# Softmax denominators in the attention phase: earlier group schedule, last key tile summed on the tensor engine, and the order of the sync queue within a head

A Trainium2 kernel in raw Bass, reviewed for correctness before it was run.

## The reference

~~~python
import numpy as np
import jax
import jax.numpy as jnp
def _softmax(x, axis=-1):
    return jax.nn.softmax(x, axis=axis)
def _gelu(x):
    return jax.nn.gelu(x, approximate=True)
def _silu(x):
    return jax.nn.silu(x)
def _sigmoid(x):
    return jax.nn.sigmoid(x)
def _layernorm(x, axis=-1, eps=1e-05):
    m = jnp.mean(x, axis=axis, keepdims=True)
    v = jnp.var(x, axis=axis, keepdims=True)
    return (x - m) / jnp.sqrt(v + eps)
def _scatter_add(tgt, idx, src, axis=0):
    return tgt.at[idx].add(src)
def _segment_sum(src, seg, n):
    return jax.ops.segment_sum(src, seg, n)
kernel_name = 'mk_decoder_preln_d1_seqx_r2_9cd521'
def setup_inputs(seed: int=0):
    np.random.seed(seed)
    _w = jnp.asarray
    def _rec_inputs():
        import jax
        import jax.numpy as jnp
        _rk = jax.random.key(seed)
        x = 7.22e-05 + 1 * jax.random.normal(jax.random.fold_in(_rk, 1), (2, 2048, 512), jnp.float32)
        _lenS = 2048 - jax.random.randint(jax.random.fold_in(_rk, 7), (2,), 0, max(1, 2048 // 4) + 1, jnp.int32)
        _lenS2 = 77 - jax.random.randint(jax.random.fold_in(_rk, 8), (2,), 0, max(1, 77 // 4) + 1, jnp.int32)
        _ctx_1024P = jax.random.normal(jax.random.fold_in(_rk, 11), (2, 16, 512), jnp.float32)
        _ctx_1024c = jax.random.dirichlet(jax.random.fold_in(_rk, 511), 0.3 * jnp.ones((16,), jnp.float32), (2, 77))
        _ctx_1024t = jnp.einsum('bsk,bkd->bsd', _ctx_1024c, _ctx_1024P)
        _ctx_1024t = _ctx_1024t * jax.lax.rsqrt(jnp.mean(jnp.square(_ctx_1024t)) + 1e-12) * 0.953939
        ctx_1024 = 4.13588e-05 + 0.999923 * (_ctx_1024t + 0.3 * jax.random.normal(jax.random.fold_in(_rk, 611), (2, 77, 512), jnp.float32))
        _validS = jnp.arange(2048)[None, :] < _lenS[:, None]
        _validS2 = jnp.arange(77)[None, :] < _lenS2[:, None]
        _causal = jnp.tril(jnp.ones((2048, 2048), dtype=bool))
        mask_BxS2_ik0 = jnp.where(jnp.broadcast_to(_validS2[:, :], (2, 77)), 0, 1).astype(jnp.int32)
        return (x, ctx_1024, mask_BxS2_ik0)
    x, ctx_1024, mask_BxS2_ik0 = _rec_inputs()
    def _L0_attn_setup():
        import math
        import jax, jax.numpy as jnp
        import numpy as np
        H, DK = (16, 64)
        NUM_BUCKETS, MAX_DIST = (32, 128)
        def _relative_position_buckets(S):
            ctx = jnp.arange(S, dtype=jnp.int32)[:, None]
            mem = jnp.arange(S, dtype=jnp.int32)[None, :]
            rp = mem - ctx
            nb = NUM_BUCKETS // 2
            rb = (rp > 0).astype(jnp.int32) * nb
            n = jnp.abs(rp)
            max_exact = nb // 2
            is_small = n < max_exact
            large = max_exact + (jnp.log(jnp.maximum(n, 1).astype(jnp.float32) / max_exact) / math.log(MAX_DIST / max_exact) * (nb - max_exact)).astype(jnp.int32)
            large = jnp.minimum(large, nb - 1)
            return rb + jnp.where(is_small, n, large)
        key = jax.random.key(seed)
        ks = jax.random.split(key, 6)
        B, S, D = (4, 512, 512)
        inner = H * DK
        std = 0.02
        return {'hidden_states': jax.random.normal(ks[0], (B, S, D), jnp.float32), 'Wq': jax.random.normal(ks[1], (inner, D), jnp.float32) * std, 'Wk': jax.random.normal(ks[2], (inner, D), jnp.float32) * std, 'Wv': jax.random.normal(ks[3], (inner, D), jnp.float32) * std, 'Wo': jax.random.normal(ks[4], (D, inner), jnp.float32) * std, 'rel_bias': jax.random.normal(ks[5], (NUM_BUCKETS, H), jnp.float32) * std}
    _L0_attn_all = _L0_attn_setup()
    _L0_attn_in = {k: v for k, v in _L0_attn_all.items() if k in ('Wq', 'Wk', 'Wv', 'Wo', 'rel_bias')}
    del _L0_attn_all
    def _L0_xattn_setup():
        import jax, jax.numpy as jnp
        import numpy as np
        EMBED = 512
        HEADS = 16
        HEAD_DIM = EMBED // HEADS
        B, S = (4, 1024)
        key = jax.random.key(seed)
        ks = jax.random.split(key, 12)
        sc = 1.0 / np.sqrt(EMBED)
        inp = {'query': jax.random.normal(ks[0], (B, S, EMBED), jnp.float32), 'keys': jax.random.normal(ks[1], (B, S, EMBED), jnp.float32), 'values': jax.random.normal(ks[2], (B, S, EMBED), jnp.float32), 'mask': jax.random.randint(ks[3], (B, S), 0, 2, jnp.int32), 'Wq': jax.random.normal(ks[4], (EMBED, EMBED), jnp.float32) * sc, 'bq': jnp.zeros((EMBED,), jnp.float32), 'Wk': jax.random.normal(ks[5], (EMBED, EMBED), jnp.float32) * sc, 'bk': jnp.zeros((EMBED,), jnp.float32), 'Wv': jax.random.normal(ks[6], (EMBED, EMBED), jnp.float32) * sc, 'bv': jnp.zeros((EMBED,), jnp.float32), 'Wo': jax.random.normal(ks[7], (EMBED, EMBED), jnp.float32) * sc, 'bo': jnp.zeros((EMBED,), jnp.float32)}
        return inp
    _L0_xattn_all = _L0_xattn_setup()
    _L0_xattn_in = {k: v for k, v in _L0_xattn_all.items() if k in ('Wq', 'bq', 'Wk', 'bk', 'Wv', 'bv', 'Wo', 'bo')}
    del _L0_xattn_all
    def _L0_ffn_setup():
        import jax, jax.numpy as jnp
        import numpy as np
        from functools import partial
        DIM = 512
        LIGHT_HID = 256
        HEAVY_HID = 2048
        NUM_HEAVY = 512
        N_ITERS = 50
        K_ROUTE = 8.0
        EPS = 0.1
        def rms_norm(x, gamma):
            norm = jnp.linalg.norm(x, axis=-1, keepdims=True)
            normed = x / jnp.maximum(norm, 1e-12)
            return normed * x.shape[-1] ** 0.5 * gamma
        def ffn(x, gamma, w1, b1, w2, b2):
            h = rms_norm(x, gamma)
            h = jax.nn.gelu(h @ w1 + b1, approximate=False)
            return h @ w2 + b2
        def coor_descent_route(x, routing_token, num_tokens):
            s = jnp.einsum('bnd,d->bn', x, routing_token)
            constant = EPS * jnp.log(jnp.asarray(K_ROUTE, dtype=s.dtype))
            b0 = -jax.nn.relu(s)
            a0 = jnp.zeros((s.shape[0], 1), dtype=s.dtype)
            def step(carry, _):
                a_prev, b = carry
                a = constant - EPS * jax.nn.logsumexp((s + b) / EPS, axis=-1, keepdims=True)
                b = -jax.nn.relu(s + a)
                return ((a, b), None)
            (a, b), _ = jax.lax.scan(step, (a0, b0), None, length=N_ITERS)
            scores = jnp.exp((s + a + b) / EPS)
            sel_scores, sel_idx = jax.lax.top_k(scores, num_tokens)
            sel_scores = sel_scores + jax.lax.stop_gradient(1.0 - sel_scores)
            return (sel_scores, sel_idx)
        key = jax.random.key(seed)
        ks = jax.random.split(key, 12)
        def lin(k, fan_in, fan_out):
            lim = 1.0 / np.sqrt(fan_in)
            kw, kb = jax.random.split(k)
            w = jax.random.uniform(kw, (fan_in, fan_out), jnp.float32, -lim, lim)
            b = jax.random.uniform(kb, (fan_out,), jnp.float32, -lim, lim)
            return (w, b)
        x = jax.random.normal(ks[0], (4, 4096, DIM), jnp.float32)
        routing_token = jax.random.normal(ks[1], (DIM,), jnp.float32)
        gamma_light = jnp.ones((DIM,), jnp.float32)
        w1_l, b1_l = lin(ks[2], DIM, LIGHT_HID)
        w2_l, b2_l = lin(ks[3], LIGHT_HID, DIM)
        gamma_heavy = jnp.ones((DIM,), jnp.float32)
        w1_h, b1_h = lin(ks[4], DIM, HEAVY_HID)
        w2_h, b2_h = lin(ks[5], HEAVY_HID, DIM)
        return dict(x=x, routing_token=routing_token, gamma_light=gamma_light, w1_light=w1_l, b1_light=b1_l, w2_light=w2_l, b2_light=b2_l, gamma_heavy=gamma_heavy, w1_heavy=w1_h, b1_heavy=b1_h, w2_heavy=w2_h, b2_heavy=b2_h)
    _L0_ffn_all = _L0_ffn_setup()
    _L0_ffn_in = {k: v for k, v in _L0_ffn_all.items() if k in ('routing_token', 'gamma_light', 'w1_light', 'b1_light', 'w2_light', 'b2_light', 'gamma_heavy', 'w1_heavy', 'b1_heavy', 'w2_heavy', 'b2_heavy')}
    del _L0_ffn_all
    return {'x': x, 'ctx_1024': ctx_1024, 'mask_BxS2_ik0': mask_BxS2_ik0, 'L0_attn_Wq': _L0_attn_in['Wq'], 'L0_attn_Wk': _L0_attn_in['Wk'], 'L0_attn_Wv': _L0_attn_in['Wv'], 'L0_attn_Wo': _L0_attn_in['Wo'], 'L0_attn_rel_bias': _L0_attn_in['rel_bias'], 'L0_xattn_Wq': _L0_xattn_in['Wq'], 'L0_xattn_bq': _L0_xattn_in['bq'], 'L0_xattn_Wk': _L0_xattn_in['Wk'], 'L0_xattn_bk': _L0_xattn_in['bk'], 'L0_xattn_Wv': _L0_xattn_in['Wv'], 'L0_xattn_bv': _L0_xattn_in['bv'], 'L0_xattn_Wo': _L0_xattn_in['Wo'], 'L0_xattn_bo': _L0_xattn_in['bo'], 'L0_ffn_routing_token': _L0_ffn_in['routing_token'], 'L0_ffn_gamma_light': _L0_ffn_in['gamma_light'], 'L0_ffn_w1_light': _L0_ffn_in['w1_light'], 'L0_ffn_b1_light': _L0_ffn_in['b1_light'], 'L0_ffn_w2_light': _L0_ffn_in['w2_light'], 'L0_ffn_b2_light': _L0_ffn_in['b2_light'], 'L0_ffn_gamma_heavy': _L0_ffn_in['gamma_heavy'], 'L0_ffn_w1_heavy': _L0_ffn_in['w1_heavy'], 'L0_ffn_b1_heavy': _L0_ffn_in['b1_heavy'], 'L0_ffn_w2_heavy': _L0_ffn_in['w2_heavy'], 'L0_ffn_b2_heavy': _L0_ffn_in['b2_heavy']}
def reference(x, ctx_1024, mask_BxS2_ik0, L0_attn_Wq, L0_attn_Wk, L0_attn_Wv, L0_attn_Wo, L0_attn_rel_bias, L0_xattn_Wq, L0_xattn_bq, L0_xattn_Wk, L0_xattn_bk, L0_xattn_Wv, L0_xattn_bv, L0_xattn_Wo, L0_xattn_bo, L0_ffn_routing_token, L0_ffn_gamma_light, L0_ffn_w1_light, L0_ffn_b1_light, L0_ffn_w2_light, L0_ffn_b2_light, L0_ffn_gamma_heavy, L0_ffn_w1_heavy, L0_ffn_b1_heavy, L0_ffn_w2_heavy, L0_ffn_b2_heavy):
    import jax
    import jax.numpy as jnp
    def _L0_attn_ref(hidden_states, Wq, Wk, Wv, Wo, rel_bias):
        import math
        import jax, jax.numpy as jnp
        import numpy as np
        H, DK = (16, 64)
        NUM_BUCKETS, MAX_DIST = (32, 128)
        def _relative_position_buckets(S):
            ctx = jnp.arange(S, dtype=jnp.int32)[:, None]
            mem = jnp.arange(S, dtype=jnp.int32)[None, :]
            rp = mem - ctx
            nb = NUM_BUCKETS // 2
            rb = (rp > 0).astype(jnp.int32) * nb
            n = jnp.abs(rp)
            max_exact = nb // 2
            is_small = n < max_exact
            large = max_exact + (jnp.log(jnp.maximum(n, 1).astype(jnp.float32) / max_exact) / math.log(MAX_DIST / max_exact) * (nb - max_exact)).astype(jnp.int32)
            large = jnp.minimum(large, nb - 1)
            return rb + jnp.where(is_small, n, large)
        B, S, D = hidden_states.shape
        def proj(W):
            return (hidden_states @ W.T).reshape(B, S, H, DK).transpose(0, 2, 1, 3)
        q, k, v = (proj(Wq), proj(Wk), proj(Wv))
        scores = jnp.einsum('bhqd,bhkd->bhqk', q, k)
        bias = rel_bias[_relative_position_buckets(S)]
        scores = scores + bias.transpose(2, 0, 1)[None]
        attn = jax.nn.softmax(scores, axis=-1)
        ctx = jnp.einsum('bhqk,bhkd->bhqd', attn, v)
        ctx = ctx.transpose(0, 2, 1, 3).reshape(B, S, H * DK)
        return ctx @ Wo.T
    def _L0_xattn_ref(query, keys, values, mask, Wq, bq, Wk, bk, Wv, bv, Wo, bo):
        import jax, jax.numpy as jnp
        import numpy as np
        EMBED = 512
        HEADS = 16
        HEAD_DIM = EMBED // HEADS
        B, S = (4, 1024)
        N, Lq, _ = query.shape
        Lk = keys.shape[1]
        q = (query @ Wq.T + bq).reshape(N, Lq, HEADS, HEAD_DIM).transpose(0, 2, 1, 3)
        k = (keys @ Wk.T + bk).reshape(N, Lk, HEADS, HEAD_DIM).transpose(0, 2, 1, 3)
        v = (values @ Wv.T + bv).reshape(N, Lk, HEADS, HEAD_DIM).transpose(0, 2, 1, 3)
        energy = jnp.einsum('bhqd,bhkd->bhqk', q, k)
        energy = jnp.where(mask[:, None, None, :] == 0, jnp.float32(-1e+20), energy)
        attention = jax.nn.softmax(energy / np.sqrt(HEAD_DIM), axis=-1)
        out = jnp.einsum('bhqk,bhkd->bhqd', attention, v)
        out = out.transpose(0, 2, 1, 3).reshape(N, Lq, EMBED)
        return out @ Wo.T + bo
    def _L0_ffn_ref(x, routing_token, gamma_light, w1_light, b1_light, w2_light, b2_light, gamma_heavy, w1_heavy, b1_heavy, w2_heavy, b2_heavy):
        import jax, jax.numpy as jnp
        import numpy as np
        from functools import partial
        DIM = 512
        LIGHT_HID = 256
        HEAVY_HID = 2048
        NUM_HEAVY = 512
        N_ITERS = 50
        K_ROUTE = 8.0
        EPS = 0.1
        def rms_norm(x, gamma):
            norm = jnp.linalg.norm(x, axis=-1, keepdims=True)
            normed = x / jnp.maximum(norm, 1e-12)
            return normed * x.shape[-1] ** 0.5 * gamma
        def ffn(x, gamma, w1, b1, w2, b2):
            h = rms_norm(x, gamma)
            h = jax.nn.gelu(h @ w1 + b1, approximate=False)
            return h @ w2 + b2
        def coor_descent_route(x, routing_token, num_tokens):
            s = jnp.einsum('bnd,d->bn', x, routing_token)
            constant = EPS * jnp.log(jnp.asarray(K_ROUTE, dtype=s.dtype))
            b0 = -jax.nn.relu(s)
            a0 = jnp.zeros((s.shape[0], 1), dtype=s.dtype)
            def step(carry, _):
                a_prev, b = carry
                a = constant - EPS * jax.nn.logsumexp((s + b) / EPS, axis=-1, keepdims=True)
                b = -jax.nn.relu(s + a)
                return ((a, b), None)
            (a, b), _ = jax.lax.scan(step, (a0, b0), None, length=N_ITERS)
            scores = jnp.exp((s + a + b) / EPS)
            sel_scores, sel_idx = jax.lax.top_k(scores, num_tokens)
            sel_scores = sel_scores + jax.lax.stop_gradient(1.0 - sel_scores)
            return (sel_scores, sel_idx)
        bsz = x.shape[0]
        light_out = ffn(x, gamma_light, w1_light, b1_light, w2_light, b2_light)
        sel_scores, sel_idx = coor_descent_route(x, routing_token, NUM_HEAVY)
        batch_range = jnp.arange(bsz)[:, None]
        routed = x[batch_range, sel_idx]
        routed_out = ffn(routed, gamma_heavy, w1_heavy, b1_heavy, w2_heavy, b2_heavy)
        routed_out = routed_out * sel_scores[..., None]
        heavy_out = jnp.zeros_like(x).at[batch_range, sel_idx].set(routed_out)
        return light_out + heavy_out
    x = x + _L0_attn_ref(_layernorm(x, axis=-1), L0_attn_Wq, L0_attn_Wk, L0_attn_Wv, L0_attn_Wo, L0_attn_rel_bias)
    x = x + _L0_xattn_ref(_layernorm(x, axis=-1), ctx_1024, ctx_1024, mask_BxS2_ik0, L0_xattn_Wq, L0_xattn_bq, L0_xattn_Wk, L0_xattn_bk, L0_xattn_Wv, L0_xattn_bv, L0_xattn_Wo, L0_xattn_bo)
    x = x + _L0_ffn_ref(_layernorm(x, axis=-1), L0_ffn_routing_token, L0_ffn_gamma_light, L0_ffn_w1_light, L0_ffn_b1_light, L0_ffn_w2_light, L0_ffn_b2_light, L0_ffn_gamma_heavy, L0_ffn_w1_heavy, L0_ffn_b1_heavy, L0_ffn_w2_heavy, L0_ffn_b2_heavy)
    return x
_drawn_inputs = setup_inputs
def setup_inputs(seed=0):
    import zlib
    import numpy as np
    out = dict(_drawn_inputs(seed))
    spreads = {'L0_xattn_bq': (0.0, 0.1),
     'L0_xattn_bk': (0.0, 2.0),
     'L0_xattn_bv': (0.0, 0.1),
     'L0_xattn_bo': (0.0, 0.1),
     'L0_ffn_gamma_light': (1.0, 0.2),
     'L0_ffn_gamma_heavy': (1.0, 0.6)}
    factors = {'L0_attn_rel_bias': 64.0,
     'L0_ffn_b1_light': 7.587,
     'L0_ffn_b1_heavy': 8.0,
     'L0_ffn_b2_heavy': 8.0}
    for name, (base, spread) in spreads.items():
        noise = np.random.default_rng([zlib.crc32(name.encode()), seed]).standard_normal(out[name].shape)
        drawn = base * np.exp(spread * noise) if base else spread * noise
        out[name] = jnp.asarray(drawn.astype(out[name].dtype))
    for name, factor in factors.items():
        out[name] = (out[name] * factor).astype(out[name].dtype)
    return out
~~~

## The kernel before

This version passed the check below.

Parts that the change does not touch are left out, as marked.

~~~python
from contextlib import ExitStack
import concourse.bass as bass
from concourse import mybir
F32 = mybir.dt.float32
F32R = mybir.dt.float32r
I32 = mybir.dt.int32
U32 = mybir.dt.uint32
ALU = mybir.AluOpType
ACT = mybir.ActivationFunctionType
AX = mybir.AxisListType
P = 128
NB, S, D = 2, 2048, 512
H, DK = 16, 64
INNER = H * DK
KT = D // P
NT = S // P
BUCKETS, MAX_DIST = 32, 128
EPS = 1e-5
NH = NB * H
QW = 1024
QBLK = S // QW
STEPS = QBLK * NT
GROUPS = STEPS // 2
HALF_GROUPS = GROUPS // QBLK
NEAR = 3 * P
RT = 512
FAR_AFTER, FAR_BEFORE = BUCKETS // 2 - 1, BUCKETS - 1
PT_RING = 4
BLOCKS = S // 512
LOOKBACK = 2 * P
def near_columns(step):
    qb, kt = divmod(step, NT)
    first = (kt - 1) * P
    a = max(first, qb * QW, 0)
    b = min(first + NEAR, (qb + 1) * QW)
    return (a - qb * QW, b - qb * QW, a - first) if a < b else None
def segments(step):
    qb, kt = divmod(step, NT)
    near = near_columns(step)
    if near is None:
        return [(0, QW, "after" if kt * P < qb * QW else "before")]
    a, b, _ = near
    parts = [(0, a, "before"), (b, QW, "after"), (a, b, "near")]
    return [p for p in parts if p[0] < p[1]]
NEAR_STEPS = [s for s in range(STEPS) if near_columns(s)]
N_NEAR = len(NEAR_STEPS)
PROJ_GROUPS = {4 * tb + 1 + i: (tb, i) for tb in range(BLOCKS) for i in range(3)}
EVAC_GROUPS = {4 * tb + 3: tb for tb in range(BLOCKS)}
SPLIT_GROUPS = {4 * (tb + 1) % GROUPS: tb for tb in range(BLOCKS)}
FIRST_MAX, LAST_MAX = 3, 2
SUM_GROUPS = {12: 0, 4: 1}
RECIP_GROUPS = {13: 0, 5: 1}
CONTEXT_GROUPS = {14: 0, 6: 1}
PART = 2 * 512 // P
FILLS_MAX, FILLS_SCORE = 16 * 2 * BLOCKS, 16 * (3 * BLOCKS + 1)
def max_tile(g):
    if g <= LAST_MAX:
        return 0, NT - 1 - LAST_MAX + g
    return 1, g - FIRST_MAX
def attention(nc, io, scr):
    with ExitStack() as c:
        def sb(name, shape, dt=F32):
            return c.enter_context(nc.sbuf_tensor(name, shape, dt))
        def sem(name):
            return nc.alloc_semaphore(name)
        xn_hi = sb("xn_hi", [P, KT, S], F32R)
        xn_lo = sb("xn_lo", [P, KT, S], F32R)
        stacks = sb("stacks", [P, 2, 4, S], F32R)
        QA, KA, QB, KX = range(4)
        first_keys = sb("first_keys", [P, 2, LOOKBACK], F32R)
        c_q = sb("c_q", [P, S])
        c_k = sb("c_k", [P, S])
        c_d = sb("c_d", [P, LOOKBACK + S])
        v_head = sb("v_head", [P, 2, NT, DK])
        probs = sb("probs", [P, PT_RING, QW])
        acc = sb("acc", [P, QBLK, QW])
        near_bias = sb("near_bias", [P, 2, NEAR])
        near_s = sb("near_s", [P, 2, NEAR])
# ... lines 79 to 88 left out
        ident = sb("ident", [P, P])
        ones = sb("ones", [P, DK])
        maxes = sb("maxes", [P, NT, 2])
        max_q = sb("max_q", [P, NT])
# ... lines 93 to 102 left out
        rtab = c_d[0:H, RT:2 * RT]
        wv_in = probs[:, :, :].rearrange("p a (b n) -> p (a b) n", n=1024)
        wv_hi = stacks[:, 1, 0:2, :].rearrange("p a (b n) -> p (a b) n", n=1024)
        wv_lo = stacks[:, 0, 0:2, :].rearrange("p a (b n) -> p (a b) n", n=1024)
        ps = c.enter_context(nc.psum_tensor("ps", [P, 8, 512], F32))
        SC, PV, PB, MX = 0, 4, 5, 6
        names = """const_ready consts_in bias_table bias_mm bias_stored wv_in wv_hi wv_lo stat
            moment rstd1 rstd2 xn turned xhi xlo vps vout w_in w_hi w_split
            proj q_hi k_own k_hi q_lo step step_hi step_lo fill_max fill_score
            maxed max_done neg1 neg_ready neg_stored neg_in
            scored biased exped summed pved summ sum_out spread recip recip_stored recip_in
            ctx_raw ctx near_tab held ctx_stored zeros lead""".split()
        s = {n: sem("a_" + n) for n in names}
# ... lines 116 to 122 left out
        scr_ctx = scr["ctx"].rearrange("b h e s -> (b h) e s")
        def past(engine, name, value):
            if not isinstance(value, int) or value > 0:
                engine.wait_ge(name, value)
# ... lines 127 to 135 left out
        def parts(n):
            inside = not isinstance(n, int)
            carry = inside or n > 0
            own = inside or n >= 0
            nxt = inside or -1 <= n < NH - 1
            prep = inside or n < NH - 2
            return carry, own, nxt, prep
        def has_max(n, g):
            _, own, nxt, _ = parts(n)
            return own if g <= LAST_MAX else nxt
        @block.gpsimd
        def _(pool):
            pool.memset(ones[:], 1.0)
            pool.memset(expo[:], -0.5)
            pool.memset(ident[:], 0.0).then_inc(s["zeros"], 1)
# ... lines 151 to 154 left out
            for side in range(2):
                pool.memset(first_keys[0:1, side, :].bitcast(F32), 1.0)
            pool.affine_select(out=ident[:], in_=ident[:], compare_op=ALU.not_equal, fill=1.0, base=0,
                               pattern=[[-1, P]], channel_multiplier=1).then_inc(s["const_ready"], 1)
            with pool.Fori(0, NB) as b:
                for t in range(NT):
                    g = b * NT + t
                    pool.wait_ge(s["rstd1"], g + 1)
                    pool.tensor_tensor(rstd[:, t % 2, 1:2], rstd[:, t % 2, 0:1], expo[:], ALU.pow).then_inc(s["rstd2"], 1)
            def head(n, k, side):
                carry, own, nxt, prep = parts(n)
                if prep:
                    pool.wait_ge(s["w_hi"], n + 3)
                    pool.tensor_tensor(w_lo[:], w_in[:], w_hi[:].bitcast(F32), ALU.subtract).then_inc(s["w_split"], 1)
                if not own:
                    return
                for st in range(STEPS):
                    qb, kt = divmod(st, NT)
                    if kt == 0:
                        continue
                    pool.wait_ge(s["exped"], n * STEPS + st + 1)
                    pr = probs[:, st % PT_RING, :]
                    if kt == 1:
                        past(pool, s["sum_out"], 2 * n + qb - 1)
                        pool.tensor_tensor(acc[:, qb, :], probs[:, (st - 1) % PT_RING, :], pr, ALU.add).then_inc(s["summed"], 2)
                    else:
                        pool.wait_ge(s["summed"], n * STEPS + st)
                        pool.tensor_tensor(acc[:, qb, :], acc[:, qb, :], pr, ALU.add).then_inc(s["summed"], 1)
            heads(pool, head)
        @block.sync
        def _(sp):
            sp.dma_start(rb_in[:], io["rel_bias"]).then_inc(s["consts_in"], 16)
            sp.dma_start(bucket, io["bucket"]).then_inc(s["consts_in"], 16)
            sp.dma_start(rb_t[:], io["rel_bias_t"]).then_inc(s["consts_in"], 16)
            sp.dma_start(wv_in, io["wv"]).then_inc(s["wv_in"], 16)
            sp.dma_start(w_in[:], io["wqk"][0]).then_inc(s["w_in"], 16)
            for n in s["xn_stored"] + s["vstored"]:
                sp.sem_inc(n, 1)
            def store_rows(group):
                cols = slice(group * 512, (group + 1) * 512)
                sp.wait_ge(s["xlo"], group * 4 + 4)
                sp.dma_start(scr["xn"][0][:, :, cols], xn_hi[:, :, cols].bitcast(F32)).then_inc(s["xn_stored"][group], 16)
                sp.dma_start(scr["xn"][1][:, :, cols], xn_lo[:, :, cols].bitcast(F32)).then_inc(s["xn_stored"][group], 16)
            def norms(b, batch):
                for t in range(NT):
                    if b or t >= 2:
# ... lines 201 to 218 left out
            def guard(m, side, half):
                sp.wait_ge(s["neg_ready"], 2 * m + half + 1)
                sp.sem_inc(s["held"], 1)
                past(sp, s["neg_in"], 16 * (2 * m + half))
                sp.dma_start(scr["neg"][half].rearrange("(p t) -> p t", p=P), neg_max[:, half * 8:half * 8 + 8].bitcast(F32)).then_inc(s["neg_stored"], 16)
                sp.wait_ge(s["neg_stored"], 32 * m + 16 * half + 16)
                sp.dma_start(stacks[0:1, side, QB, half * QW:(half + 1) * QW].bitcast(F32).rearrange("o (t p) -> o t p", p=P),
                             scr["neg"][half].rearrange("(o p t) -> o t p", o=1, p=P), allow_slow_non_contiguous=True).then_inc(s["neg_in"], 16)
            def fill(m, side):
                past(sp, s["scored"], (m - 1) * STEPS)
                for tb in range(BLOCKS):
                    cols = slice(tb * 512, (tb + 1) * 512)
                    sp.wait_ge(s["k_hi"], 4 * m + tb + 1)
                    sp.wait_ge(s["step_lo"], 4 * m + tb + 1)
                    sp.dma_start(stacks[:, side, KX, cols].bitcast(F32), c_k[:, cols]).then_inc(s["fill_max"], 16)
                    sp.dma_start(stacks[:, side, QA, cols].bitcast(F32), c_q[:, cols]).then_inc(s["fill_max"], 16)
                for tb in range(BLOCKS):
                    cols = slice(tb * 512, (tb + 1) * 512)
                    own = slice(LOOKBACK + tb * 512, LOOKBACK + (tb + 1) * 512)
                    for half in range(2):
                        sp.dma_start(stacks[64 * half:64 * half + 64, side, KA, cols].bitcast(F32), c_d[0:64, own]).then_inc(s["fill_score"], 16)
                    sp.dma_start(stacks[64:128, side, QB, cols].bitcast(F32), c_q[0:64, cols]).then_inc(s["fill_score"], 16)
                sp.dma_start(first_keys[64:128, side, :].bitcast(F32), c_k[64:128, 0:LOOKBACK]).then_inc(s["fill_score"], 16)
            def divisors(n, qb):
                sp.wait_ge(s["sum_out"], 2 * n + qb + 1)
                for half in range(2):
                    rows = slice(64 * half, 64 * half + 64)
                    sp.dma_start(part[rows, :], sums[64 * half:64 * half + 1, :].rearrange("o (p c) -> o p c", c=PART)).then_inc(s["spread"], 16)
                sp.wait_ge(s["recip"], 2 * n + qb + 1)
                sp.sem_inc(s["held"], 1)
                past(sp, s["recip_in"], 64 * n + 32 * qb)
                sp.dma_start(scr["inv"][qb].rearrange("(p c) -> p c", c=PART), part_inv[:]).then_inc(s["recip_stored"], 16)
                sp.wait_ge(s["recip_stored"], 32 * n + 16 * qb + 16)
                for half in range(2):
                    sp.dma_start(sums[64 * half:64 * half + 64, :],
                                 scr["inv"][qb, half * 512:(half + 1) * 512].partition_broadcast(64)).then_inc(s["recip_in"], 16)
            def store_ctx(n, qb):
                sp.wait_ge(s["ctx"], 2 * n + qb + 1)
                for half in range(2):
                    q0 = qb * QW + half * 512
                    sp.dma_start(scr_ctx[n, :, q0:q0 + 512], ctx_out[64 * half:64 * half + 64, :]).then_inc(s["ctx_stored"], 16)
            def xn_block(tb, reload):
                if reload:
                    cols = slice(tb * 512, (tb + 1) * 512)
                    sp.wait_ge(s["proj"], 4 * H - BLOCKS + tb + 1)
                    sp.dma_start(xn_hi[:, :, cols].bitcast(F32), scr["xn"][0][:, :, cols]).then_inc(s["xn_ready"][tb], 16)
                    sp.dma_start(xn_lo[:, :, cols].bitcast(F32), scr["xn"][1][:, :, cols]).then_inc(s["xn_ready"][tb], 16)
                else:
                    sp.sem_inc(s["xn_ready"][tb], 32)
            def head(n, side, h_next=None, h_weights=None, reload=False):
                carry, own, nxt, prep = parts(n)
                if nxt:
                    fill(n + 1, 1 - side)
                    past(sp, s["pved"], n * STEPS)
                    sp.dma_start(v_head[:, 1 - side, :, :], scr_v[n + 1]).then_inc(s["v_in"][1 - side], 16)
                    sp.dma_start(near_bias[:, 1 - side, :], scr["near"][h_next]).then_inc(s["near_in"][1 - side], 16)
                    sp.dma_start(far_bias[:, 1 - side, :], scr["rconst"][h_next].partition_broadcast(P)).then_inc(s["far_in"][1 - side], 16)
                if h_weights is not None:
                    sp.wait_ge(s["w_split"], n + 3)
                    sp.dma_start(w_in[:], io["wqk"][h_weights]).then_inc(s["w_in"], 16)
                    xn_block(0, reload)
                if own:
                    guard(n, side, 1)
                if carry:
                    divisors(n - 1, 1)
                    store_ctx(n - 1, 1)
                if h_weights is not None:
                    xn_block(1, reload)
                if nxt:
                    guard(n + 1, 1 - side, 0)
                if h_weights is not None:
                    xn_block(2, reload)
                if own:
                    divisors(n, 0)
                    store_ctx(n, 0)
                if h_weights is not None:
                    xn_block(3, reload)
            head(-2, 0, None, 1)
            head(-1, 1, 0, 2)
            head(0, 0, 1, 3)
            with sp.Fori(0, H // 2 - 2) as j:
                n = j * 2 + 1
                head(n, 1, n + 1, n + 3)
                head(n + 1, 0, n + 2, n + 4)
            head(H - 3, 1, H - 2, 0, reload=True)
            head(H - 2, 0, H - 1, 1)
            head(H - 1, 1, 0, 2)
            with sp.Fori(0, H // 2 - 2) as j:
                n = j * 2 + H
                head(n, 0, j * 2 + 1, j * 2 + 3)
                head(n + 1, 1, j * 2 + 2, j * 2 + 4)
            head(NH - 4, 0, H - 3, H - 1)
            head(NH - 3, 1, H - 2)
            head(NH - 2, 0, H - 1)
            head(NH - 1, 1)
            divisors(NH - 1, 1)
            store_ctx(NH - 1, 1)
            sp.wait_ge(s["ctx_stored"], NH * QBLK * 32)
        @block.tensor
        def _(pe):
            pe.wait_ge(s["consts_in"], 48)
            pe.matmul(ps[0:H, MX, :], rb_in[:], bucket, start=True, stop=True).then_inc(s["bias_mm"], 1)
            pe.wait_ge(s["const_ready"], 1)
            w, xs = (w_hi, w_lo), (xn_hi, xn_lo)
            TERMS = [(k, i, j) for k in range(KT) for i, j in ((0, 0), (0, 1), (1, 0))]
            PIECE = len(TERMS) // 3
# ... lines 325 to 337 left out
                        pe.wait_ge(s["wv_lo"], 1)
                    for half in range(2):
                        v = 2 * t + half
                        if v >= 4:
                            pe.wait_ge(s["vout"], b * (2 * NT) + v - 3)
                        for at, (k, i, j) in enumerate(TERMS):
                            mm = pe.matmul(ps[:, 2 + v % 4, :], xs[i][:, k, t * P:(t + 1) * P],
                                           (wv_hi, wv_lo)[j][:, k, half * 512:(half + 1) * 512],
                                           start=at == 0, stop=at == len(TERMS) - 1)
                        mm.then_inc(s["vps"], 1)
                for t in range(NT + 1):
                    if t < NT:
                        turn(t)
                    if t >= 1:
                        values(t - 1)
            def project(m, tb, piece):
                if piece == 0:
                    past(pe, s["step_lo"], 4 * m + tb)
                    if tb == 1:
                        past(pe, s["sum_out"], 2 * (m - 2))
                    if tb == 3:
                        past(pe, s["sum_out"], 2 * (m - 2) + 1)
                    if tb == 0:
                        pe.wait_ge(s["w_split"], m + 1)
                    pe.wait_ge(s["xn_ready"][tb], (m + 1) * 32)
                for a in range(PIECE * piece, PIECE * (piece + 1)):
                    kk, wi, xi = TERMS[a]
                    mm = pe.matmul(ps[:, PB, :], w[wi][:, kk, :], xs[xi][:, kk, tb * 512:(tb + 1) * 512],
                                   start=a == 0, stop=a == len(TERMS) - 1)
                if piece == 2:
                    mm.then_inc(s["proj"], 1)
            def max_half(n, side, g, pair, i):
                late, qt = max_tile(g)
                m, mside = (n + 1, 1 - side) if late else (n, side)
                if i == 0:
                    if late and g == FIRST_MAX and pair == 0:
                        pe.wait_ge(s["fill_max"], FILLS_MAX * (m + 1))
                    past(pe, s["max_done"], NT * 2 * m + 2 * qt + pair)
                kc = 2 * pair + i
                mm = pe.matmul(ps[:, MX + i, :], stacks[0:64, mside, QA, qt * P:(qt + 1) * P],
                               stacks[0:64, mside, KX, kc * 512:(kc + 1) * 512], start=True, stop=True)
                if i == 1:
                    mm.then_inc(s["maxed"], 1)
            def score(side, st, half, kind):
                qb, kt = divmod(st, NT)
                keys = slice(kt * P, (kt + 1) * P)
                q = slice(qb * QW + half * 512, qb * QW + half * 512 + 512)
                out = ps[:, SC + 2 * (st % 2) + half, :]
                if kind == "first":
                    return pe.matmul(out, first_keys[:, side, keys], stacks[:, side, QB, q], start=True, stop=True)
                if kind == "high":
                    return pe.matmul(out, stacks[:, side, KA, keys], stacks[:, side, QA, q], start=False, stop=True, skip_group_check=True)
                return pe.matmul(out, stacks[64:128, side, KX, keys], stacks[64:128, side, QB, q], start=False, stop=True, skip_group_check=True)
            def row_tiles(n, side, g, which, own, base):
                for i in range(2):
# ... lines 393 to 395 left out
                        max_half(n, side, g, which, i)
                if base and which == 1:
                    mm.then_inc(s["scored"], 1)
            def value(n, k, side, st):
                qb, kt = divmod(st, NT)
                if st == 0:
                    pe.wait_ge(s["v_in"][side], k * 16 + 16)
                if kt == 0:
                    past(pe, s["ctx_raw"], 2 * n + qb)
                for half in range(2):
                    mm = pe.matmul(ps[64 * half:64 * half + 64, PV, :], v_head[:, side, kt, :],
                                   probs[:, st % PT_RING, half * 512:(half + 1) * 512],
                                   start=kt == 0, stop=kt == NT - 1)
                mm.then_inc(s["pved"], 1)
            def sum_of(n, qb, stepped):
                pe.wait_ge(s["step_lo"], stepped)
                past(pe, s["sum_out"], 2 * n + qb)
                pe.wait_ge(s["summed"], n * STEPS + NT * (qb + 1))
                pe.matmul(ps[0:64, PB, :], ones[:], acc[:, qb, 0:512], start=True, stop=True)
                pe.matmul(ps[64:128, PB, :], ones[:], acc[:, qb, 512:1024], start=True, stop=True).then_inc(s["summ"], 1)
            def head(n, k, side):
                carry, own, nxt, prep = parts(n)
                for g in range(GROUPS):
                    start = g % HALF_GROUPS == 0
                    if own:
                        past(pe, s["exped"], n * STEPS + 2 * g - 1)
                        if g == 0:
                            pe.wait_ge(s["fill_score"], FILLS_SCORE * (n + 1))
                        if start:
                            pe.wait_ge(s["neg_in"], 16 * (2 * n + g // HALF_GROUPS + 1))
                    row_tiles(n, side, g, 0, own, own and not start)
                    for which in range(2):
                        if not own:
                            continue
                        if which == 1:
                            past(pe, s["exped"], n * STEPS + 2 * g)
                        st = 2 * g + which
                        if start:
# ... lines 434 to 442 left out
                    if own and g > 0:
                        value(n, k, side, 2 * g - 2)
                        value(n, k, side, 2 * g - 1)
                    elif carry and g == 0:
                        value(n - 1, None, 1 - side, STEPS - 2)
                        value(n - 1, None, 1 - side, STEPS - 1)
                    if g in SUM_GROUPS:
                        qb = SUM_GROUPS[g]
                        of = n if qb == 0 else n - 1
                        if own if qb == 0 else carry:
                            sum_of(of, qb, 4 * (n + 2) + g // 4 if prep else 4 * NH)
            pe.wait_ge(s["vout"], NB * 2 * NT)
            heads(pe, head)
# ... lines 456 to 460 left out
        def _(act):
# ... lines 462 to 488 left out
            def split_w(m):
                act.wait_ge(s["w_in"], 16 * (m + 1))
                past(act, s["proj"], 4 * m)
                act.copy(w_hi[:], w_in[:]).then_inc(s["w_hi"], 1)
            def queries_out(m, tb):
                cols = slice(tb * 512, (tb + 1) * 512)
                act.wait_ge(s["proj"], 4 * m + tb + 1)
                if tb == 0:
                    past(act, s["fill_max"], FILLS_MAX * m)
                    past(act, s["fill_score"], FILLS_SCORE * m)
                act.copy(c_q[0:64, cols].bitcast(F32R), ps[0:64, PB, :]).then_inc(s["q_hi"], 1)
            def keys_out(m, tb):
                act.copy(c_d[64:128, LOOKBACK + tb * 512:LOOKBACK + (tb + 1) * 512], ps[64:128, PB, :]).then_inc(s["k_own"], 1)
                act.copy(c_k[0:64, tb * 512:(tb + 1) * 512].bitcast(F32R), ps[64:128, PB, :]).then_inc(s["k_hi"], 1)
            def step_hi(m, tb):
                act.wait_ge(s["step"], 4 * m + tb + 1)
                act.copy(c_d[0:64, LOOKBACK + tb * 512:LOOKBACK + (tb + 1) * 512].bitcast(F32R), ps[0:64, PB, :]).then_inc(s["step_hi"], 1)
            def sums_out(n, qb):
                act.wait_ge(s["summ"], 2 * n + qb + 1)
                past(act, s["ctx"], 2 * n + qb)
                act.copy(sums[:], ps[:, PB, :]).then_inc(s["sum_out"], 1)
            def values_out(n, qb):
                act.wait_ge(s["pved"], n * STEPS + NT * (qb + 1))
                past(act, s["ctx_stored"], 32 * (2 * n + qb))
                act.copy(ctx_out[:], ps[:, PV, :]).then_inc(s["ctx_raw"], 1)
            def exp(n, k, side, st):
                act.wait_ge(s["scored"], n * STEPS + st + 1)
                if st == 0:
                    act.wait_ge(s["far_in"][side], k * 16 + 16)
                past(act, s["pved"], n * STEPS + st - PT_RING + 1)
                past(act, s["summed"], n * STEPS + st - PT_RING + 1)
                sc = ps[:, SC + 2 * (st % 2):SC + 2 * (st % 2) + 2, :].rearrange("p a n -> p (a n)")
                if st in NEAR_STEPS:
                    act.wait_ge(s["biased"], n * N_NEAR + NEAR_STEPS.index(st) + 1)
                for a, z, which in segments(st):
                    if which == "near":
                        ins = act.activation(probs[:, st % PT_RING, a:z], near_s[:, st % 2, 0:z - a], ACT.Exp)
                    else:
                        bias = {"before": far_bias[:, side, 1:2], "after": far_bias[:, side, 0:1]}[which]
                        ins = act.activation(probs[:, st % PT_RING, a:z], sc[:, a:z], ACT.Exp, bias=bias)
                ins.then_inc(s["exped"], 1)
            def head(n, k, side):
                carry, own, nxt, prep = parts(n)
                for g in range(GROUPS):
                    if g == 0 and prep:
                        split_w(n + 2)
                    if own:
                        exp(n, k, side, 2 * g)
                    if prep and g in EVAC_GROUPS:
                        queries_out(n + 2, EVAC_GROUPS[g])
# ... lines 539 to 546 left out
                    if prep and g in EVAC_GROUPS:
                        keys_out(n + 2, EVAC_GROUPS[g])
                    if g == 0 and carry:
                        values_out(n - 1, 1)
                    if g == HALF_GROUPS and own:
                        values_out(n, 0)
                    if g in SUM_GROUPS:
                        qb = SUM_GROUPS[g]
                        if own if qb == 0 else carry:
                            sums_out(n if qb == 0 else n - 1, qb)
            heads(act, head)
            values_out(NH - 1, 1)
            sums_out(NH - 1, 1)
        @block.vector
        def _(dve):
# ... lines 562 to 601 left out
            def largest(n, side, g, pair):
                late, qt = max_tile(g)
                m = n + 1 if late else n
                at = NT * 2 * m + 2 * qt + pair
                dve.wait_ge(s["maxed"], at + 1)
                dve.tensor_reduce(maxes[:, qt, pair:pair + 1], ps[:, MX:MX + 2, :], AX.XY, ALU.max).then_inc(s["max_done"], 1)
            def guards(m, k, side, half):
                q = slice(half * 8, half * 8 + 8)
                dve.wait_ge(s["max_done"], NT * 2 * m + NT * (half + 1))
                dve.tensor_reduce(max_q[:, q], maxes[:, q, :], AX.X, ALU.max).then_inc(s["neg1"], 1)
                dve.wait_ge(s["neg1"], 2 * m + half + 1)
                if half == 0:
                    dve.wait_ge(s["far_in"][side], k * 16 + 16)
                past(dve, s["neg_stored"], 16 * (2 * m + half - 1))
                dve.tensor_scalar(neg_max[:, q], max_q[:, q], -1.0, far_bias[:, side, 2:3], ALU.mult, ALU.subtract).then_inc(s["neg_ready"], 1)
            def near(n, k, side, st):
# ... lines 618 to 625 left out
            def queries_low(m, tb):
                cols = slice(tb * 512, (tb + 1) * 512)
                dve.wait_ge(s["q_hi"], 4 * m + tb + 1)
                dve.tensor_tensor(c_q[64:128, cols].bitcast(F32R), ps[0:64, PB, :], c_q[0:64, cols], ALU.subtract).then_inc(s["q_lo"], 1)
            def step(m, tb):
                dve.wait_ge(s["k_hi"], 4 * m + tb + 1)
                dve.wait_ge(s["q_lo"], 4 * m + tb + 1)
                dve.tensor_tensor(ps[0:64, PB, :], ps[64:128, PB, :], c_d[64:128, tb * 512:(tb + 1) * 512], ALU.subtract).then_inc(s["step"], 1)
            def step_lo(m, tb):
                cols = slice(tb * 512, (tb + 1) * 512)
                dve.wait_ge(s["step_hi"], 4 * m + tb + 1)
                dve.tensor_tensor(c_k[64:128, cols].bitcast(F32R), ps[0:64, PB, :], c_d[0:64, LOOKBACK + tb * 512:LOOKBACK + (tb + 1) * 512],
                                  ALU.subtract).then_inc(s["step_lo"], 1)
            def reciprocals(n, qb):
                dve.wait_ge(s["spread"], 64 * n + 32 * qb + 32)
                past(dve, s["recip_stored"], 32 * n + 16 * qb)
                dve.reciprocal(part_inv[:], part[:]).then_inc(s["recip"], 1)
            def context(n, qb):
# ... lines 644 to 646 left out
            def head(n, k, side):
                carry, own, nxt, prep = parts(n)
                for g in range(GROUPS):
                    stepped = None
# ... lines 651 to 672 left out
                    if g == LAST_MAX and own:
                        guards(n, k, side, 1)
                    for groups, act_on in ((RECIP_GROUPS, reciprocals), (CONTEXT_GROUPS, context)):
                        if g in groups:
                            qb = groups[g]
                            if own if qb == 0 else carry:
                                act_on(n if qb == 0 else n - 1, qb)
            heads(dve, head)
            reciprocals(NH - 1, 1)
            context(NH - 1, 1)
    return all_of(s)
def all_of(s):
    return [x for v in s.values() for x in (v if isinstance(v, tuple) else (v,))]
TB = 4
NTILES = NB * NT
NBLK = NTILES // TB
CD, CL, CH, CK = 512, 77, 16, 32
CM = CD // P
HPT = P // CK
LIGHT = 256
LM = LIGHT // P
MASKED = -1e20
AGES = 4
def middle(nc, io, scr, out):
    with ExitStack() as c:
        def sb(name, shape, dt=F32):
            return c.enter_context(nc.sbuf_tensor("m_" + name, shape, dt))
        def sem(name):
            return nc.alloc_semaphore("m_" + name)
# ... lines 702 to 739 left out
        ps = c.enter_context(nc.psum_tensor("m_ps", [P, 8, 512], F32))
# ... lines 741 to 752 left out
        LOADS_KV = [(wk2, "wk2"), (wv2, "wv2"), (bk, "bk")]
# ... lines 754 to 757 left out
        N_KV = 16 * (len(LOADS_KV) + 3)
# ... lines 759 to 762 left out
        def iterations(engine, iteration):
            for j in range(AGES):
                iteration(j, j, lambda age, j=j: age <= j)
            with engine.Fori(1, NBLK) as i:
                for a in range(TB):
                    iteration(i * TB + a, a, lambda age: True)
            for j in range(NTILES, NTILES + AGES - 1):
                iteration(j, j % TB, lambda age, j=j: j - age < NTILES)
        @block.sync
        def _(sp):
# ... lines 773 to 786 left out
            for dst, name in ROWS_2:
                sp.dma_start(dst[:], io[name].partition_broadcast(P)).then_inc(s["weights_2"], 16)
            def iteration(j, a, here, last=False):
                side = a % 2
                if here(0) and not last:
# ... lines 792 to 1119 left out
HEAVY, NUM_HEAVY = 2048, 512
HM = HEAVY // P
HT = NUM_HEAVY // P
N_ITERS, K_ROUTE, ROUTE_EPS = 50, 8.0, 0.1
LOWEST_EXP = -87.33654
UNROLL = 5
LEVEL_BITS, LEVELS = 6, 5
def routed(nc, io, scr, out, index):
    with ExitStack() as c:
        def sb(name, shape, dt=F32):
            return c.enter_context(nc.sbuf_tensor("r_" + name, shape, dt))
        def sem(name):
            return nc.alloc_semaphore("r_" + name)
# ... lines 1133 to 1166 left out
        ps = c.enter_context(nc.psum_tensor("r_ps", [P, 8, 512], F32))
# ... lines 1168 to 1173 left out
        LOADS = [(w1, "w1h"), (w2, "w2h"), (gamma, "gamma_h"), (b1, "b1h"), (tokens, "tokens"), (steps, "steps"), (above, "above")]
        ROWS = [(b2, "b2h"), (places, "places")]
        N_LOADS = 16 * (len(LOADS) + len(ROWS))
# ... lines 1177 to 1210 left out
        def _(pe):
            pe.wait_ge(s["const"], 1)
            with pe.Fori(0, N_ITERS // UNROLL) as r:
                for i in (r * UNROLL + u for u in range(UNROLL)):
                    pe.wait_ge(s["ex"], i + 1)
                    pe.matmul(ps[:, 0, 0:NB * NT], ones[:], ex[:].rearrange("p b t -> p (b t)"), start=True, stop=True).then_inc(s["mm"], 1)
            pe.wait_ge(s["score"], 1)
            for t in range(NT):
# ... lines 1219 to 1223 left out
            for lv in range(LEVELS):
                pe.wait_ge(s["en"], lv + 1)
                pe.matmul(ps[:, 0, 0:1], own[:], enough[:], start=True, stop=True).then_inc(s["en_mm"], 1)
            pe.wait_ge(s["edge_own"], 1)
            pe.matmul(ps[:, 0, 0:NB], ones[:], edge_own[:], start=True, stop=True).then_inc(s["edge_mm"], 1)
            pe.wait_ge(s["over"], 1)
            pe.wait_ge(s["weights"], N_LOADS)
            flat = lambda a: a[:].rearrange("p b t -> p (b t)")
            pe.matmul(ps[:, 1, 0:32], ones[:], flat(over), start=True, stop=True)
            pe.matmul(ps[:, 2, 0:32], ones[:], flat(tie), start=True, stop=True)
            pe.matmul(ps[:, 3, 0:32], above[:], flat(tie), start=True, stop=True).then_inc(s["mm1"], 1)
            pe.wait_ge(s["sel"], 1)
            pe.matmul(ps[:, 4, 0:32], ones[:], flat(pick), start=True, stop=True)
            pe.matmul(ps[:, 5, 0:32], above[:], flat(pick), start=True, stop=True).then_inc(s["mm2"], 1)
            for b in range(NB):
                for t in range(NT):
# ... lines 1240 to 1418 left out
def program(nc, io, out):
    scr = {}
    index = [[nc.alloc_sbuf_tensor(f"index{b}{t}", [P, 1], I32) for t in range(HT)] for b in range(NB)]
    rt = nc.dram_tensor("scr_rtab", (H, RT), F32, kind="Internal")
    scr["rtab_h"] = rt
    scr["rtab"] = rt.ap()
    scr["rconst"] = nc.dram_tensor("scr_rconst", (H, 4), F32, kind="Internal").ap()
    scr["near"] = nc.dram_tensor("scr_near", (H, P, NEAR), F32, kind="Internal").ap()
    scr["v"] = nc.dram_tensor("scr_v", (NB, H, P, NT, DK), F32, kind="Internal").ap()
    scr["xn"] = nc.dram_tensor("scr_xn", (2, P, KT, S), F32, kind="Internal").ap()
    scr["ctx"] = nc.dram_tensor("scr_ctx", (NB, H, DK, S), F32, kind="Internal").ap()
    scr["inv"] = nc.dram_tensor("scr_inv", (QBLK, QW), F32, kind="Internal").ap()
    scr["neg"] = nc.dram_tensor("scr_neg", (QBLK, QW), F32, kind="Internal").ap()
    clear(nc, attention(nc, io, scr))
    scr["r3"] = nc.dram_tensor("scr_r3", (NB * S, D), F32, kind="Internal").ap()
    scr["s"] = nc.dram_tensor("scr_s", (NBLK, P, TB), F32, kind="Internal").ap()
    clear(nc, middle(nc, io, scr, out))
    routed(nc, io, scr, out, index)
def kernel(**inputs):
# ... lines 1438 to 1473 left out
    for name, arr in arrays.items():
        arr = np.ascontiguousarray(arr)
        feeds["in_" + name] = arr
        io[name] = nc.dram_tensor("in_" + name, arr.shape, mb.dt.from_np(arr.dtype), kind="ExternalInput").ap()
    out = nc.dram_tensor("out_0", (NB, S, D), F32, kind="ExternalOutput").ap()
# ... lines 1479 to 1496 left out
~~~

## The change

The change finishes each query block's softmax denominator earlier. Pool stops accumulating at the next-to-last key tile, and PE adds the last tile's probabilities straight from the `probs` ring with a second pair of ones-matmuls. Sum, reciprocal and context work therefore move four groups forward, and the sync queue issues `divisors` before the guard and context-store work. A new `summ` wait in `exp` keeps the ring slot that PE now reads, and the projection waits on `sum_out` move to the blocks that follow the new sum groups.

~~~diff
--- before.py
+++ after.py
@@ -47,11 +47,11 @@
 PROJ_GROUPS = {4 * tb + 1 + i: (tb, i) for tb in range(BLOCKS) for i in range(3)}
 EVAC_GROUPS = {4 * tb + 3: tb for tb in range(BLOCKS)}
 SPLIT_GROUPS = {4 * (tb + 1) % GROUPS: tb for tb in range(BLOCKS)}
 FIRST_MAX, LAST_MAX = 3, 2
-SUM_GROUPS = {12: 0, 4: 1}
-RECIP_GROUPS = {13: 0, 5: 1}
-CONTEXT_GROUPS = {14: 0, 6: 1}
+SUM_GROUPS = {8: 0, 0: 1}
+RECIP_GROUPS = {9: 0, 1: 1}
+CONTEXT_GROUPS = {10: 0, 2: 1}
 PART = 2 * 512 // P
 FILLS_MAX, FILLS_SCORE = 16 * 2 * BLOCKS, 16 * (3 * BLOCKS + 1)
 def max_tile(g):
     if g <= LAST_MAX:
@@ -169,18 +169,18 @@
                 if not own:
                     return
                 for st in range(STEPS):
                     qb, kt = divmod(st, NT)
-                    if kt == 0:
+                    if kt in (0, NT - 1):
                         continue
                     pool.wait_ge(s["exped"], n * STEPS + st + 1)
                     pr = probs[:, st % PT_RING, :]
                     if kt == 1:
                         past(pool, s["sum_out"], 2 * n + qb - 1)
                         pool.tensor_tensor(acc[:, qb, :], probs[:, (st - 1) % PT_RING, :], pr, ALU.add).then_inc(s["summed"], 2)
                     else:
                         pool.wait_ge(s["summed"], n * STEPS + st)
-                        pool.tensor_tensor(acc[:, qb, :], acc[:, qb, :], pr, ALU.add).then_inc(s["summed"], 1)
+                        pool.tensor_tensor(acc[:, qb, :], acc[:, qb, :], pr, ALU.add).then_inc(s["summed"], 2 if kt == NT - 2 else 1)
             heads(pool, head)
         @block.sync
         def _(sp):
             sp.dma_start(rb_in[:], io["rel_bias"]).then_inc(s["consts_in"], 16)
@@ -276,22 +276,24 @@
                 if h_weights is not None:
                     sp.wait_ge(s["w_split"], n + 3)
                     sp.dma_start(w_in[:], io["wqk"][h_weights]).then_inc(s["w_in"], 16)
                     xn_block(0, reload)
+                if carry:
+                    divisors(n - 1, 1)
                 if own:
                     guard(n, side, 1)
                 if carry:
-                    divisors(n - 1, 1)
                     store_ctx(n - 1, 1)
                 if h_weights is not None:
                     xn_block(1, reload)
+                if own:
+                    divisors(n, 0)
                 if nxt:
                     guard(n + 1, 1 - side, 0)
+                if own:
+                    store_ctx(n, 0)
                 if h_weights is not None:
                     xn_block(2, reload)
-                if own:
-                    divisors(n, 0)
-                    store_ctx(n, 0)
                 if h_weights is not None:
                     xn_block(3, reload)
             head(-2, 0, None, 1)
             head(-1, 1, 0, 2)
@@ -352,11 +354,11 @@
                         values(t - 1)
             def project(m, tb, piece):
                 if piece == 0:
                     past(pe, s["step_lo"], 4 * m + tb)
-                    if tb == 1:
+                    if tb == 0:
                         past(pe, s["sum_out"], 2 * (m - 2))
-                    if tb == 3:
+                    if tb == 2:
                         past(pe, s["sum_out"], 2 * (m - 2) + 1)
                     if tb == 0:
                         pe.wait_ge(s["w_split"], m + 1)
                     pe.wait_ge(s["xn_ready"][tb], (m + 1) * 32)
@@ -410,10 +412,16 @@
             def sum_of(n, qb, stepped):
                 pe.wait_ge(s["step_lo"], stepped)
                 past(pe, s["sum_out"], 2 * n + qb)
                 pe.wait_ge(s["summed"], n * STEPS + NT * (qb + 1))
-                pe.matmul(ps[0:64, PB, :], ones[:], acc[:, qb, 0:512], start=True, stop=True)
-                pe.matmul(ps[64:128, PB, :], ones[:], acc[:, qb, 512:1024], start=True, stop=True).then_inc(s["summ"], 1)
+                last = probs[:, (NT - 1) % PT_RING, :]
+                for half in range(2):
+                    cols = slice(half * 512, (half + 1) * 512)
+                    pe.matmul(ps[64 * half:64 * half + 64, PB, :], ones[:], acc[:, qb, cols], start=True, stop=False)
+                for half in range(2):
+                    cols = slice(half * 512, (half + 1) * 512)
+                    mm = pe.matmul(ps[64 * half:64 * half + 64, PB, :], ones[:], last[:, cols], start=False, stop=True)
+                mm.then_inc(s["summ"], 1)
             def head(n, k, side):
                 carry, own, nxt, prep = parts(n)
                 for g in range(GROUPS):
                     start = g % HALF_GROUPS == 0
@@ -516,8 +524,10 @@
                 if st == 0:
                     act.wait_ge(s["far_in"][side], k * 16 + 16)
                 past(act, s["pved"], n * STEPS + st - PT_RING + 1)
                 past(act, s["summed"], n * STEPS + st - PT_RING + 1)
+                if st % NT == PT_RING - 1:
+                    past(act, s["summ"], 2 * n + st // NT)
                 sc = ps[:, SC + 2 * (st % 2):SC + 2 * (st % 2) + 2, :].rearrange("p a n -> p (a n)")
                 if st in NEAR_STEPS:
                     act.wait_ge(s["biased"], n * N_NEAR + NEAR_STEPS.index(st) + 1)
                 for a, z, which in segments(st):
~~~

## The check

The check is the build for the chip, then a run in the instruction-level simulator with its race detector on. The run must end, and the outputs must be finite and agree with the reference within bounds. The ways it can end:

A. it passes
B. a data race: two accesses to the same memory (SBUF, PSUM or DRAM) that nothing orders, a PSUM bank conflict among them
C. a semaphore race: a wait that different increments can meet, or an increment or clear that is not ordered with a wait and can change what the wait sees
D. deadlock or hang: instructions wait on each other for ever, whether the build finds the cycle, the simulator stops, or the run times out
E. NaN or inf turns up in an output or on the way
F. wrong values: finite, but they differ from the reference by more than the check allows
G. a read of memory that was never written or still holds another tile's data, or an access out of bounds
H. the build refuses the kernel: no space, an operand or instruction that the hardware rules do not allow, or a check of the builder such as low-precision accumulation
I. the chip stops the program with an error

## The review, before the run

**`summed` counts.** Per query block Pool now adds 2 at kt 1, 1 at each of kt 2..13 and 2 at kt 14, which makes 16 as before. Pool's own wait `n * STEPS + st` holds at every kt, and `sum_of`'s `NT * (qb + 1)` is met after kt 14. Safe.

**`probs` slot 3.** Steps 15 and 31 are now read by PE in `sum_of`. By then PE has passed `past(pe, s["exped"], n * STEPS + 2 * g)`, which covers step 15 at g 8 and the previous head's step 31 at g 0. Overwriting happens at steps 19 and 3, and `past(act, s["summ"], 2 * n + st // NT)` asks for 2n+1 and 2n there, the right counts. Safe.

**PSUM bank PB.** At g 8 `sum_of` waits `step_lo` 4(n+2)+2, and at g 0 it waits 4(n+2). The next projections start at groups 9 and 1. They wait on `sum_out` 2n+1 (tb 2) and 2n (tb 0), with m = n+2. Safe.

**Accumulation.** The two halves lie in different quadrants of one bank. By the Trainium skill's PSUM page, a start clears the written bits only over the quadrants written. `value` already interleaves halves this way. Safe.

**`sums`, `part`, `acc`, `ctx_out`.** `sums_out` waits `ctx`, `divisors` waits `recip` and `recip_in`, Pool's kt 1 waits `sum_out`, and `values_out` waits `ctx_stored`. All counts still fit.

**Sync queue against DVE.** This is the doubtful place. In an ordinary head `xn_block` only increments a semaphore, so SP reaches `divisors(n - 1, 1)` during group 0. DVE's `reciprocals` at group 1 then merely waits for DMAs.

The head called as `head(H - 3, 1, H - 2, 0, reload=True)` is different. There n = 13, and `xn_block(0, reload)` runs before `divisors(12, 1)`. It does `sp.wait_ge(s["proj"], 4 * H - BLOCKS + tb + 1)`, which is 61. That increment comes from `project(15, 0, 2)`, the third piece of block 0, at PE group 3 of this same head.

- DVE, end of group 1: `reciprocals(12, 1)` waits `spread` >= 64·12 + 32 + 32 = 832. After `divisors(12, 0)` the count is 800. The missing 32 come from `divisors(12, 1)`, behind SP's wait.
- PE, group 2: `max_half` with pair 1 waits `max_done` >= 32·13 + 2·15 + 1 = 447. DVE's group 1 leaves 446. Number 447 is `largest(n, side, 2, 0)`, in DVE group 2, behind the blocked reciprocal.
- PE therefore cannot reach group 3, and `proj` stays at 60.
- SP waits for `proj` 61.

The cycle is SP → PE → DVE → SP. The left-out lines do not rescue it: `largest` and `max_half` both take their tile from `max_tile(g)` of their own group, and both queues run in order. `exp` of step 4, a near step, should wait on DVE's group 2 bias as well.

Before the change the reciprocal stood at group 5. DVE could serve groups 2 to 4, PE passed group 3, and SP was released. Moving `divisors` ahead of `guard` but leaving it behind `xn_block(0, reload)` does not keep up with the move to group 1.

**Other trips.** The second half is safe in the reload head: `xn_block(1)` needs PE group 7, while DVE first needs `divisors(13, 0)` at group 9. `xn_block(2)` and `xn_block(3)` follow `divisors(13, 0)`. Heads 0 to 12 show no cycle, nor any race or wrong value that would fail earlier.

**Numerics.** The same fp32 probabilities are summed in another order, which is harmless.

Least trust: `xn_block(0, reload)` ahead of `divisors(n - 1, 1)` in head H-3, against `RECIP_GROUPS` 1.

A 5%, B 2%, C 1%, D 89%, E 0.5%, F 1%, G 0.5%, H 0.5%, I 0.5%

Forecast: D.

## The result

The version deadlocked.

~~~text
DeadlockException: Deadlock detected!
simulate(): machine quiescent with 30 timeline(s) still parked — deadlock:
  core 0 I-12587: parked on SemWait { wait: SyncWait { sync_type: semaphore, id: 144, ant_name: Some("a_spread"), wait_mode: sem_ge_reg, wait_value: None, wait_reg: Some("DVE_tmp_7987") }, receive_overhead_ns: 11 }
  core 0 I-1351: parked on SemWait { wait: SyncWait { sync_type: semaphore, id: 121, ant_name: Some("a_proj"), wait_mode: sem_ge_imm, wait_value: Some(61), wait_reg: None }, receive_overhead_ns: 0 }
  core 0 I-263: parked on SemWait { wait: SyncWait { sync_type: semaphore, id: 139, ant_name: Some("a_exped"), wait_mode: sem_ge_reg, wait_value: None, wait_reg: Some("Pool_tmp_260") }, receive_overhead_ns: 8 }
  core 0 I-3491: parked on DeviceAcquire { device: Engine { engine: PE, component: WAIT_STAGE }, role: OTHER, parts: DeviceParts { mask: 65535, mode: 0 } }
  core 0 I-3491: parked on SemWait { wait: SyncWait { sync_type: semaphore, id: 132, ant_name: Some("a_max_done"), wait_mode: sem_ge_reg, wait_value: None, wait_reg: Some("PE_tmp_3488") }, receive_overhead_ns: 29 }
  core 0 I-3492: parked on DeviceAcquire { device: Engine { engine: PE, component: WAIT_STAGE }, role: OTHER, parts: DeviceParts { mask: 65535, mode: 0 } }
  core 0 I-3493: parked on DeviceAcquire { device: Engine { engine: PE, component: WAIT_STAGE }, role: OTHER, parts: DeviceParts { mask: 65535, mode: 0 } }
  core 0 I-3494: parked on DeviceAcquire { device: Engine { engine: PE, component: WAIT_STAGE }, role: OTHER, parts: DeviceParts { mask: 65535, mode: 0 } }
  core 0 I-3495: parked on DeviceAcquire { device: Engine { engine: PE, component: WAIT_STAGE }, role: OTHER, parts: DeviceParts { mask: 65535, mode: 0 } }
  core 0 I-3496: parked on DeviceAcquire { device: Engine { engine: PE, component: WAIT_STAGE }, role: OTHER, parts: DeviceParts { mask: 65535, mode: 0 } }
  core 0 I-3497: parked on DeviceAcquire { device: Engine { engine: PE, component: WAIT_STAGE }, role: OTHER, parts: DeviceParts { mask: 65535, mode: 0 } }
  core 0 I-3499: parked on DeviceAcquire { device: Engine { engine: PE, component: WAIT_STAGE }, role: OTHER, parts: DeviceParts { mask: 65535, mode: 0 } }
  core 0 I-6185: parked on SemWait { wait: SyncWait { sync_type: semaphore, id: 138, ant_name: Some("a_biased"), wait_mode: sem_ge_reg, wait_value: None, wait_reg: Some("Activation_tmp_6182") }, receive_overhead_ns: 8 }
  core 0 I-6186: parked on DeviceAcquire { device: Engine { engine: Activation, component: WAIT_STAGE }, role: OTHER, parts: DeviceParts { mask: 65535, mode: 0 } }
[cut]
~~~

## The repair

A later version passed the same check. Against the failing version:

~~~diff
--- before.py
+++ after.py
@@ -270,26 +270,26 @@
                 if nxt:
                     fill(n + 1, 1 - side)
                     past(sp, s["pved"], n * STEPS)
                     sp.dma_start(v_head[:, 1 - side, :, :], scr_v[n + 1]).then_inc(s["v_in"][1 - side], 16)
                     sp.dma_start(near_bias[:, 1 - side, :], scr["near"][h_next]).then_inc(s["near_in"][1 - side], 16)
                     sp.dma_start(far_bias[:, 1 - side, :], scr["rconst"][h_next].partition_broadcast(P)).then_inc(s["far_in"][1 - side], 16)
                 if h_weights is not None:
                     sp.wait_ge(s["w_split"], n + 3)
                     sp.dma_start(w_in[:], io["wqk"][h_weights]).then_inc(s["w_in"], 16)
-                    xn_block(0, reload)
                 if carry:
                     divisors(n - 1, 1)
                 if own:
                     guard(n, side, 1)
                 if carry:
                     store_ctx(n - 1, 1)
                 if h_weights is not None:
+                    xn_block(0, reload)
                     xn_block(1, reload)
                 if own:
                     divisors(n, 0)
                 if nxt:
                     guard(n + 1, 1 - side, 0)
                 if own:
                     store_ctx(n, 0)
                 if h_weights is not None:
                     xn_block(2, reload)
~~~

## Which parts matter

Each of these was run through the same check:

- only the part of the repair at lines 279 to 279 (from `xn_block(0, reload)`) of the failing version: deadlocked, as before
- only the part of the repair at lines 287 to 287 (from `xn_block(1, reload)`) of the failing version: deadlocked, as before

## Why

The cause is the order of two calls in SP's `head`, together with the new `RECIP_GROUPS = {9: 0, 1: 1}`. SP runs `xn_block(0, reload)` before `divisors(n - 1, 1)`. In most heads `xn_block` only increments `xn_ready`. In `head(H - 3, 1, H - 2, 0, reload=True)` it first executes `sp.wait_ge(s["proj"], 4 * H - BLOCKS + tb + 1)`.

With H = 16, BLOCKS = 4 and tb = 0 that value is 61. It is the immediate 61 on `a_proj` in the message. No other visible SP line waits on `proj` with that number, so SP's position is fixed: head n = 13, in front of `divisors(12, 1)`.

The code order in that head is as follows.

- **SP:** waits for `proj` 61, then `divisors(12, 1)`, whose two DMAs raise `spread` by 32.
- **DVE:** group 1 holds `reciprocals(12, 1)`, which waits for `spread` >= 64·12 + 32 + 32 = 832. The 25 `divisors` calls through `divisors(12, 0)` give 800. Group 2's `largest` and `guards` stand behind this wait.
- **PE:** group 2 holds `max_half`, whose wait on `max_done` depends on DVE's `largest`. Group 3 holds the third piece of `project(15, 0, ...)`, which raises `proj` from 60 to 61.

So DVE waits for SP, SP waits for PE, and PE waits for DVE. The message lists the same three semaphores: `a_spread` with a DVE register, `a_proj` >= 61, and `a_max_done` with a PE register. `a_biased` on Activation and `a_exped` on Pool follow from the stopped DVE and Activation.

In the version before the change `RECIP_GROUPS` put this reciprocal at group 5. DVE could serve groups 2 to 4, PE passed group 3, and SP was released. The change moved the reciprocal in front of the event SP waits for and left that wait ahead of the work the reciprocal needs.

The repair is one move written as two edits: `xn_block(0, reload)` leaves its place before `divisors(n - 1, 1)` and comes back after `store_ctx(n - 1, 1)`. SP then spreads the sums of head 12 first, DVE leaves group 1, PE reaches group 3, and `proj` reaches 61. `divisors(12, 1)`, `guard(13, 1)` and `store_ctx(12, 1)` need DVE groups 1 and 2 and no projection of group 3. The reload of block 0 is used by the projection of the next head, so the delay is harmless. This removes the cycle; it does not merely silence the check.

Each half alone deadlocked. Adding the second call keeps the first, and with it the blocking wait. Deleting the first call alone also removes the `xn_ready[0]` increments of these heads, while `pe.wait_ge(s["xn_ready"][tb], (m + 1) * 32)` still asks for them. That run most likely stopped at this other wait; its message is not printed.

The new `summed` counts, the extra matmuls in `sum_of`, the `summ` wait in `exp` and the moved `sum_out` waits stay in the repaired version, which passed. Putting only the reciprocals back at their old groups was not run.

The register values on DVE and PE are not printed. The 832 and the exact `max_done` count rest on the code.

## On a chip

Yes, it would hang: the waits form a cycle on in-order queues, and nothing in the cycle depends on timing. The Trainium skill's page on debugging hangs names unsatisfiable semaphore waits as a cause of kernel hangs, and describes the execution timeout at which a stalled run is reported. No chip run is shown.

## The review in hindsight

The review forecast D and named the cycle that the message shows. The deciding step was to stop treating `xn_block` as a plain increment and to take up the one head with `reload=True`. It computed the wait as 61, located that increment in "the third piece of block 0, at PE group 3 of this same head", and set it against a reciprocal that now stands at group 1. The immediate 61 on `a_proj` confirms this.

It also said that Activation should wait on DVE's bias, and `a_biased` is in the message. Its other figures, 832 and 447, are consistent with the semaphores listed, but the message gives registers there and not values. The claim that PE stops at pair 1 of group 2 is therefore counted from code and not confirmed by the run.

Its verdict that the `summed` counts, ring slot, PSUM groups and buffers were safe fits the repair, which leaves all of them unchanged and passes.

## What to carry to other kernels

When work is moved earlier on one engine, list everything its producer queue does before feeding it, and check that each wait there is met by an event that needs, directly or through another engine, nothing queued behind the moved consumer. Do this for every special trip: a helper that only increments in ordinary heads may block in the one head that passes another flag. When a call that signals is moved, removal and reinsertion belong together; here each half alone still deadlocked.
